# A change to a kernel

A Trainium2 kernel in raw Bass. Each change is traced through the code before it is run; then its result is given, and at the end why.

## The inputs

From the reference program:

~~~python
kernel_name = 'mk_adaln_d1_jaxref_r4_f4c4b8'
_drawn_inputs = setup_inputs
def setup_inputs(seed: int=0):
    np.random.seed(seed)
    _w = jnp.asarray
    def _L0_attn_setup():
        import jax, jax.numpy as jnp
        import numpy as np
        B, N, D_IN, D_OUT, H = (2, 512, 256, 256, 16)
        HEAD_DIM = D_OUT // H
        key = jax.random.key(seed)
        ks = jax.random.split(key, 8)
        s = 0.02
        return {'x': jax.random.normal(ks[0], (B, N, D_IN), dtype=jnp.float32), 'Wq': jax.random.normal(ks[1], (D_IN, D_OUT), dtype=jnp.float32) * s, 'Wk': jax.random.normal(ks[2], (D_IN, D_OUT), dtype=jnp.float32) * s, 'Wv': jax.random.normal(ks[3], (D_IN, D_OUT), dtype=jnp.float32) * s, 'Wo': jax.random.normal(ks[4], (D_OUT, D_OUT), dtype=jnp.float32) * s, 'bo': jnp.zeros((D_OUT,), dtype=jnp.float32), 'w': jax.random.uniform(ks[5], (H,), dtype=jnp.float32), 'v': jax.random.uniform(ks[6], (H,), dtype=jnp.float32)}
    _L0_attn_in = _L0_attn_setup()
    def _L0_ffn_setup():
        import jax, jax.numpy as jnp
        import numpy as np
        B, S, D = (4, 1024, 256)
        DD = 4 * D
        N_EXPERTS = 8
        CAPACITY = 1.0
        LN_EPS = 1e-05
        key = jax.random.key(seed)
        ks = jax.random.split(key, 8)
        s1 = 1.0 / np.sqrt(D)
        s2 = 1.0 / np.sqrt(DD)
        return {'x': jax.random.normal(ks[0], (B, S, D), jnp.float32), 'gate_w': jax.random.normal(ks[1], (N_EXPERTS, D), jnp.float32) * 0.02, 'ln_w': jnp.ones((D,), jnp.float32), 'ln_b': jnp.zeros((D,), jnp.float32), 'fc1s': jax.random.normal(ks[2], (N_EXPERTS, DD, D), jnp.float32) * s1, 'b1s': jax.random.normal(ks[3], (N_EXPERTS, DD), jnp.float32) * s1, 'fc2s': jax.random.normal(ks[4], (N_EXPERTS, D, DD), jnp.float32) * s2, 'b2s': jax.random.normal(ks[5], (N_EXPERTS, D), jnp.float32) * s2}
    _L0_ffn_in = _L0_ffn_setup()
    _L0_c = _w((lambda *s: np.random.randn(*s).astype(np.float32) * 0.05)(2, 256))
    _L0_wmod = _w((lambda *s: np.random.randn(*s).astype(np.float32) * 0.05)(256, 6 * 256) * 256 ** (-0.5))
    _d = {'L0_attn_x': _L0_attn_in['x'], 'L0_attn_Wq': _L0_attn_in['Wq'], 'L0_attn_Wk': _L0_attn_in['Wk'], 'L0_attn_Wv': _L0_attn_in['Wv'], 'L0_attn_Wo': _L0_attn_in['Wo'], 'L0_attn_bo': _L0_attn_in['bo'], 'L0_attn_w': _L0_attn_in['w'], 'L0_attn_v': _L0_attn_in['v'], 'L0_ffn_gate_w': _L0_ffn_in['gate_w'], 'L0_ffn_ln_w': _L0_ffn_in['ln_w'], 'L0_ffn_ln_b': _L0_ffn_in['ln_b'], 'L0_ffn_fc1s': _L0_ffn_in['fc1s'], 'L0_ffn_b1s': _L0_ffn_in['b1s'], 'L0_ffn_fc2s': _L0_ffn_in['fc2s'], 'L0_ffn_b2s': _L0_ffn_in['b2s'], 'L0_c': _L0_c, 'L0_wmod': _L0_wmod}
    _x0 = _d['L0_attn_x']
    _d['L0_attn_x'] = jax.random.normal(jax.random.fold_in(jax.random.key(seed), 1), (2, 2048, 256), dtype=_x0.dtype)
    del _x0
    return _d
def setup_inputs(seed=0):
    import zlib
    import numpy as np
    out = dict(_drawn_inputs(seed))
    spreads = {'L0_attn_bo': (0.0, 0.322), 'L0_ffn_ln_w': (1.0, 0.6), 'L0_ffn_ln_b': (0.0, 2.0)}
    factors = {'L0_attn_Wq': 8.0,
     'L0_attn_Wk': 8.0,
     'L0_attn_Wv': 8.0,
     'L0_attn_Wo': 8.0,
     'L0_attn_w': 8.0,
     'L0_attn_v': 8.0,
     'L0_ffn_b1s': 49.429,
     'L0_ffn_b2s': 64.0}
    for name, (base, spread) in spreads.items():
        noise = np.random.default_rng([zlib.crc32(name.encode()), seed]).standard_normal(out[name].shape)
        drawn = base * np.exp(spread * noise) if base else spread * noise
        out[name] = jnp.asarray(drawn.astype(out[name].dtype))
    for name, factor in factors.items():
        out[name] = (out[name] * factor).astype(out[name].dtype)
    return out
~~~

## The kernel

This version passes the check below. Parts that the changes do not touch are left out, as marked.

~~~python
from contextlib import ExitStack
import concourse.bass as bass
from concourse import mybir
F32 = mybir.dt.float32
BF16 = mybir.dt.bfloat16
I32 = mybir.dt.int32
U32 = mybir.dt.uint32
ALU = mybir.AluOpType
ACT = mybir.ActivationFunctionType
AX = mybir.AxisListType
P = 128
B, N, D = 2, 2048, 256
H = 16
HD = D // H
TOK = B * N
NT = TOK // P
BT = N // P
KC = D // P
E = 8
F = 4 * D
FC = F // P
CAP = TOK // E
EC = CAP // P
# ... lines 24 to 31 left out
C_ID, C_DIAG, C_FULL, C_SAME, C_BELOW, C_IOTA, C_TILE, C_ROW = (128 * i for i in range(8))
C_ROW = C_TILE + NT * E
C_W = C_ROW + NT * E
def adaln_block(nc, x, c_t, wmod, wq, wk, wv, wo, bo, dist_w, dist_v, gate_t, ln_w, ln_b,
                fc1_t, b1, fc2_t, b2, consts, out, debug=None):
    ctx = ExitStack()
    with ctx:
        def sb(name, shape, dt=F32):
            return ctx.enter_context(nc.sbuf_tensor(name, shape, dt))
        def ps(name, shape, dt=F32):
            return ctx.enter_context(nc.psum_tensor(name, shape, dt))
# ... lines 43 to 55 left out
        region_p = sb("region_p", [P, 2048])
# ... lines 57 to 64 left out
        same_expert = bconst[:, C_SAME:C_SAME + P]
        rows_before = bconst[:, C_BELOW:C_BELOW + P]
# ... lines 67 to 82 left out
        loaded = [ctx.enter_context(nc.semaphore("loaded0")), ctx.enter_context(nc.semaphore("loaded1"))]
# ... lines 84 to 94 left out
        with ExitStack() as st, nc.Block() as block:
            sem = lambda name: st.enter_context(nc.semaphore(name))
# ... lines 97 to 109 left out
            psum_xt = st.enter_context(nc.psum_tensor("psum_xt", [P, KC, GW], F32))
            psum_proj = st.enter_context(nc.psum_tensor("psum_proj", [P, PB, GW], F32))
            psum_rows = st.enter_context(nc.psum_tensor("psum_rows", [P, 2, D], F32))
            psum_val = st.enter_context(nc.psum_tensor("psum_val", [P, 2, 2, D], F32))
# ... lines 114 to 127 left out
            cs = st.enter_context(nc.sbuf_tensor("cs", [P, 4, KC, B], F32))
            dw_sb = st.enter_context(nc.sbuf_tensor("dw_sb", [P, 4], F32))
            bo_sb = st.enter_context(nc.sbuf_tensor("bo_sb", [P, D], F32))
            stats = st.enter_context(nc.sbuf_tensor("stats", [P, NT, 6], F32))
# ... lines 132 to 162 left out
            def _(pool):
                pool.dma_start(ident[:, :], consts[:, C_ID:C_ID + P]).then_inc(ld_ident, 16)
                for c in range(4):
                    if c:
                        pool.wait_ge(dist_iota, c)
                    nc.gpsimd.iota(dist[32 * c:32 * c + 32, :], [[-1, DQ]], base=N - 1 - c * DQ, channel_multiplier=0,
# ... lines 169 to 181 left out
                for u in range(4 * NG):
                    pool.wait_ge(part2, u + 1)
                    nc.gpsimd.tensor_tensor(parts[u % SPLITS][:, 2, :], rest[:, u % SPLITS, :], parts[u % SPLITS][:, 1, :],
                                            ALU.subtract).then_inc(part3, 1)
# ... lines 186 to 246 left out
            def _(dve):
                steps = [0]
                def step(ins):
                    steps[0] += 1
                    ins.then_inc(dve_step, 1)
                    dve.wait_ge(dve_step, steps[0])
                def silu():
# ... lines 254 to 256 left out
                    step(nc.vector.tensor_tensor(cs[:, 1, :, :], cs[:, 0, :, :], cs[:, 3, :, :], ALU.mult))
                    dve.sem_inc(silu_done, 1)
                    nc.vector.tensor_copy(silu_bc, cs[:, 1, :, :].unsqueeze(3).to_broadcast([P, KC, B, P])).then_inc(silu_done, 1)
                def distances():
                    dve.wait_ge(ld_dist, 32)
                    step(nc.vector.tensor_scalar(dw_sb[:, 3:4], dw_sb[:, 0:1], -1.0, None, ALU.mult))
# ... lines 263 to 274 left out
                def normed_tiles(g):
# ... lines 276 to 281 left out
                    for t in range(g * LN_GROUP, (g + 1) * LN_GROUP):
                        last = nc.vector.tensor_scalar(xn[:, t % 8, :], xs[:, t, :], moments[:, t, 0:1], rstd[:, t:t + 1],
                                                       ALU.subtract, ALU.mult)
                    last.then_inc(xn_done, 1)
                def transposed(g):
# ... lines 287 to 289 left out
                    nc.vector.tensor_scalar(ht[:, 1, g * GW:(g + 1) * GW], psum_xt[:, 1, :],
                                            modt[:, 3, g // (NG // B):g // (NG // B) + 1],
                                            modt[:, 1, g // (NG // B):g // (NG // B) + 1], ALU.mult, ALU.add).then_inc(ht1_done, 1)
                def remainder(u):
# ... lines 294 to 300 left out
                    nc.vector.tensor_tensor(a, b_, c_, ALU.subtract).then_inc(rest1, 1)
                def factors():
                    dve.wait_ge(dist_exp, 2)
                    step(nc.vector.tensor_scalar(dw_sb[:, 2:3], dw_sb[:, 2:3], 1.0, 1.0 / HD ** 0.5, ALU.add, ALU.mult))
                    step(nc.vector.tensor_scalar_add(dist, dist, 1.0))
                    step(nc.vector.reciprocal(dist, dist))
                    step(nc.vector.tensor_scalar(dist, dist, dw_sb[:, 2:3], None, ALU.mult))
                    nc.vector.memset(dist[96:P, N - 3 * DQ:DQ], 0.0).then_inc(dist_done, 1)
                def gate_rows(n):
# ... lines 310 to 312 left out
                    nc.vector.tensor_scalar(gtmp[:, 0, :], raw, 0.0, 2.0, ALU.is_ge, ALU.mult)
                    step(nc.vector.tensor_scalar(gtmp[:, 1, :], raw, -1.0, 0.25, ALU.mult, ALU.max))
# ... lines 315 to 320 left out
                    step(nc.vector.scalar_tensor_tensor(dst, gtmp[:, 0, :], -1.0, gtmp[:, 1, :], ALU.add, ALU.mult))
                    if i == 0:
                        dve.wait_ge(ld_rest, 16 * N_REST)
                        dve.wait_ge(ld_bo, 16)
                        for k in range(KC):
                            nc.vector.tensor_tensor(wo_gated[:, b, k, :], wo_sb[:, k, :], attn_gate[:, b, :], ALU.mult)
                        nc.vector.tensor_tensor(bo_gated[:, b, :], bo_sb[:, :], attn_gate[:, b, :], ALU.mult)
# ... lines 328 to 418 left out
def attention(nc, o):
    region_a, region_o, region_p = (o[k] for k in ("region_a", "region_o", "region_p"))
# ... lines 421 to 474 left out
    with ExitStack() as st, nc.Block() as block:
        sem = lambda name: st.enter_context(nc.semaphore(name))
# ... lines 477 to 484 left out
        score_ps = st.enter_context(nc.psum_tensor("score_ps", [P, SB, SW], F32))
        turn_ps = st.enter_context(nc.psum_tensor("turn_ps", [P, 2, 4 * P], F32))
        pv_ps = st.enter_context(nc.psum_tensor("pv_ps", [P, 2, 2 * P], F32))
        back_ps = st.enter_context(nc.psum_tensor("back_ps", [P, 4, P], F32))
        maxima = st.enter_context(nc.sbuf_tensor("maxima", [P, 5, NTL], F32))
        csum = st.enter_context(nc.sbuf_tensor("csum", [P, B, BT, HD + 1], F32))
        crec = st.enter_context(nc.sbuf_tensor("crec", [P, B, BT], F32))
# ... lines 492 to 660 left out
        def _(dve):
# ... lines 662 to 665 left out
            def scale(s, h):
# ... lines 667 to 688 left out
                nc.vector.tensor_tensor_reduce(out=row, in0=src, in1=factors[:, b, u0:u0 + (hi - lo) * P], scale=1.0,
                                               scalar=start, op0=ALU.mult, op1=ALU.max,
                                               accum_out=maxima[:, place, n:n + 1]).then_inc(scaled_x if act_s else scaled_y, 1)
            def shift(n, h):
# ... lines 693 to 696 left out
                nc.vector.tensor_scalar(row, row, 0.0, top(n), ALU.max, ALU.subtract).then_inc(shifted, 1)
            def emit(what, j, h):
# ... lines 699 to 703 left out
                elif what == "back":
                    b, c = j // 4, j % 4
                    dve.wait_ge(back_done, h * NC + (j + 1))
                    nc.vector.tensor_reduce(csum[:, b, 4 * c:4 * c + 4, :],
                                            back_ps[:, :, :].rearrange("p q (j r) -> p q r j", r=VW)[:, :, 0:HD + 1, :],
                                            AX.X, ALU.add).then_inc(summed, 1)
                else:
# ... lines 711 to 714 left out
                    ordered = [v.rearrange("p (m r w) d -> p r m w d", r=2, w=2)
                               for v in (csum[:, b, :, 0:HD], crec[:, b, :].unsqueeze(2).to_broadcast([P, BT, HD]))]
                    for r in range(2):
# ... lines 718 to 720 left out
                        nc.vector.tensor_tensor(dst, *parts, ALU.mult)
            over_heads(dve, emit, lead_in_tiles, tile_program)
        @block.gpsimd
        def _(pool):
            def emit(what, n, h):
# ... lines 726 to 730 left out
                if small(n):
                    wait_scaled(pool, n, h)
                    pool.sem_inc(passed_pool, 1)
                    row = rows[hi][:, lo * P:hi * P]
                    nc.gpsimd.tensor_scalar(row, row, 0.0, top(n), ALU.max, ALU.subtract).then_inc(shifted_small, 1)
                    pool.wait_ge(shifted_small, h * NSM + small_to[n])
                else:
                    pool.wait_ge(shifted, h * (NTL - NSM) + (n + 1 - small_to[n]))
                pool.sem_inc(passed_pool, 1)
                block = rows[hi][:, (hi - 1) * P:hi * P]
                nc.gpsimd.affine_select(out=block, in_=block, pattern=[[-1, P]], compare_op=ALU.is_ge, fill=MASKED,
                                        base=P - 1, channel_multiplier=-1).then_inc(masked, 1)
            def shift_x(n, lo, hi, h):
                wait_scaled(pool, n, h)
                pool.sem_inc(passed_pool, 1)
                nc.gpsimd.tensor_scalar(maxima[:, 4, n:n + 1], top(n), -1.0, 0.0, ALU.mult, ALU.add).then_inc(negated, 1)
                pool.wait_ge(negated, h * NXT + x_tiles_to[n])
                pool.sem_inc(passed_pool, 1)
                row = rows[hi][:, 0:lo * P]
                nc.gpsimd.tensor_scalar(row, row, maxima[:, 4, n:n + 1], 1.0, ALU.add, ALU.mult).then_inc(shifted_x, 1)
            over_heads(pool, emit, lead_in_tiles, tile_program)
def mixture(nc, o):
    g_ = lambda *names: [o[k] for k in names]
    x, out, normed, fc1_t, fc2_t, b2 = g_("x", "out", "normed", "fc1_t", "fc2_t", "b2")
    xs, context, ident, gates, gate_sb = g_("xs", "context", "ident", "gates", "gate_sb")
    wo_gated, bo_gated, lnw_sb, lnb_sb, b1_sb = g_("wo_gated", "bo_gated", "lnw_sb", "lnb_sb", "b1_sb")
    same_expert, rows_before, tile_of, row_of, iota_row = g_("same_expert", "rows_before", "tile_of", "row_of", "iota_row")
    region_a, region_v, region_s, region_t, region_o, region_p, region_x = g_(
        "region_a", "region_v", "region_s", "region_t", "region_o", "region_p", "region_x")
    GT = 4
    G = NT // GT
    GB = G // B
    T2 = NT // 2
# ... lines 764 to 770 stand in the diff
        xb_done, ctx_turned, ctxt_done, proj_done = sem("xb_done"), sem("ctx_turned"), sem("ctxt_done"), sem("proj_done")
        x2_done, rstd1_done, z_done, h2_done, rstd2_done = sem("x2_done"), sem("rstd1_done"), sem("z_done"), sem("h2_done"), sem("rstd2_done")
        h2_turned, h2t_done, gate_mm, gate_saved, gate_back, logits_done = (
            sem("h2_turned"), sem("h2t_done"), sem("gate_mm"), sem("gate_saved"), sem("gate_back"), sem("logits_done"))
        gbh_done, base_done, normed_done = sem("gbh_done"), sem("base_done"), sem("normed_done")
        st_out, st_normed, st_scores = sem("st_out"), sem("st_normed"), sem("st_scores")
        dve_step, cleared = sem("dve_step2"), sem("cleared2")
        centred, exped, scores_done, scores_turned = sem("centred"), sem("exped"), sem("scores_done"), sem("scores_turned")
        counted, totalled, places_done, places_turned = sem("counted"), sem("totalled"), sem("places_done"), sem("places_turned")
        onehot_done, tokens_mm, tokens_done, idx_moved = sem("onehot_done"), sem("tokens_mm"), sem("tokens_done"), sem("idx_moved")
        ld_weights, gathered = [sem("ld_weights0"), sem("ld_weights1")], [sem("gathered0"), sem("gathered1")]
        idx_copied, y_turned, yt_done = sem("idx_copied"), sem("y_turned"), sem("yt_done")
        fc1_mm, gelu_done, fc2_mm, o_done, scattered = sem("fc1_mm"), sem("gelu_done"), sem("fc2_mm"), sem("o_done"), sem("scattered")
        sum_done, kept_done, gw_step, bits_set = sem("sum_done"), sem("kept_done"), sem("gw_step"), sem("bits_set")
        var_done, sqrt_done = [sem("var1_done"), sem("var2_done")], [sem("sqrt1_done"), sem("sqrt2_done")]
        passed_pool = sem("passed_pool2")
        bank = [st.enter_context(nc.psum_tensor(f"bank{i}", [P, 512], F32)) for i in range(8)]
        ctx_ps, h2_ps, gate_ps, small_ps = bank[0:2], bank[2:4], bank[6], bank[7]
        proj_ps = [bank[4 + i][:, :].rearrange("p (t d) -> p t d", d=D) for i in range(2)]
        y_ps, fc1_ps, fc2_ps = bank[0:2], bank[2:4], bank[4:6]
        ctxt = region_s[:, 0:2048].rearrange("p (i k t) -> p i k t", i=2, k=KC)
        h2t = region_s[:, 2048:4096].rearrange("p (i k t) -> p i k t", i=2, k=KC)
        h2 = region_a[:, :].rearrange("p (t d) -> p t d", d=D)
        base = region_v[:, :].rearrange("p (t d) -> p t d", d=D)
        nrm = context
        stats = region_t[:, 0:NT * 6].rearrange("p (t s) -> p t s", s=6)
        mom = region_t[:, 192:192 + 2 * NT * 2].rearrange("p (l t s) -> p l t s", l=2, s=2)
        rst = region_t[:, 320:320 + 2 * NT].rearrange("p (l t) -> p l t", l=2)
        nmr = region_t[:, 384:384 + 2 * NT].rearrange("p (l t) -> p l t", l=2)
        gate_t_sb = region_t[:, 512:512 + 2 * P].rearrange("p (i t) -> p i t", i=2)
        scores = region_t[:, 1024:1024 + COLS].rearrange("p (h t e) -> p h t e", h=2, e=E)
        row_stat = region_t[:, 1280:1280 + 2 * NT].rearrange("p (i t) -> p i t", i=2)
# ... lines 803 to 811 stand in the diff
        place_i = region_p[:, 0:3 * COLS].bitcast(I32).rearrange("p (i c) -> p i c", i=3)
        high_hot = region_t[:, 2048:4096].bitcast(BF16).rearrange("p (r c) -> p r c", r=HIGH)
        low_hot = region_o[:, :].bitcast(BF16).rearrange("p (r c) -> p r c", r=LOW)
# ... lines 815 to 821 stand in the diff
        kept = st.enter_context(nc.sbuf_tensor("kept", [P, 2, B, EC], F32))
        w1_sb = [region_x[:, i * 4096:i * 4096 + 2048].rearrange("p (k f) -> p k f", k=KC) for i in range(2)]
        w2_sb = [region_x[:, i * 4096 + 2048:(i + 1) * 4096].rearrange("p (f d) -> p f d", d=D) for i in range(2)]
        hidden = region_a[:, 0:4096].rearrange("p (f t) -> p f t", f=FC)
        yt = region_a[:, 4096:6144].rearrange("p (i k t) -> p i k t", i=2, k=KC)
        o_sb = region_a[:, 6144:8192].rearrange("p (i c d) -> p i c d", i=2, c=EC)
# ... lines 828 to 833 stand in the diff
                emit(2 * n + 1, n, 1, True, True)
            emit(E - 2, E // 2 - 1, 0, True, False)
            emit(E - 1, E // 2 - 1, 1, False, False)
        def at(e, base=0):
            return bass.ds(e + base, 1) if not isinstance(e, int) else slice(e + base, e + base + 1)
        @block.sync
        def _(sp):
            XQ = NT // 4
            for i in range(4):
                sp.dma_start(xs[:, i * XQ:(i + 1) * XQ, :],
                             x[i * XQ * P:(i + 1) * XQ * P, :].rearrange("(t p) d -> p t d", p=P)).then_inc(ld_x[i], 16)
            for g in range(G):
                t0, t1 = g * GT, (g + 1) * GT
                sp.wait_ge(base_done, g + 1)
                sp.dma_start(out[t0 * P:t1 * P, :].rearrange("(t p) d -> p t d", p=P), base[:, t0:t1, :]).then_inc(st_out, 16)
                sp.wait_ge(normed_done, g + 1)
                sp.dma_start(normed[t0 * P:t1 * P, 0:D].rearrange("(t p) d -> p t d", p=P), nrm[:, t0:t1, :]).then_inc(st_normed, 16)
            def load(e, i):
                src = fc1_t[at(e), :, :]
                sp.dma_start(w1_sb[i], src.rearrange("o (k p) f -> p (o k) f", p=P)).then_inc(ld_weights[i], 16)
                src = fc2_t[at(e), :, :]
                sp.dma_start(w2_sb[i], src.rearrange("o (f p) d -> p (o f) d", p=P)).then_inc(ld_weights[i], 16)
                src = b2[at(e), :]
                sp.dma_start(b2_sb[:, i, :], bass.AP(tensor=src.tensor, offset=src.offset, ap=[[0, P], [1, D]])).then_inc(ld_weights[i], 16)
            sp.wait_ge(st_out, 16 * G)
            for i in range(2):
                load(i, i)
            sp.wait_ge(scores_done, 1)
            for half in range(2):
                sp.dma_start(normed[:, D:NW].rearrange("(t h p) e -> h p t e", h=2, p=P)[half], scores[:, half, :, :]).then_inc(st_scores, 16)
            sp.wait_ge(tokens_done, 1)
            for j in range(P // LOW):
                sp.dma_start(idx_all[j * LOW:(j + 1) * LOW, :, :], idx_low[:, :, j * EC:(j + 1) * EC]).then_inc(idx_moved, 16)
# ... lines 867 to 872 left out
        def _(pe):
            for s in range(G + 5):
# ... lines 875 to 889 left out
                        for k in range(KC):
                            last = nc.tensor.matmul(proj_ps[i // 2][:, i % 2, :], ctxt[:, g % 2, k, i * P:(i + 1) * P],
                                                    wo_gated[:, g // GB, k, :], start=(k == 0), stop=(k == KC - 1))
                    last.then_inc(proj_done, 1)
                if 0 <= s - 3 < G:
                    g = s - 3
                    pe.wait_ge(h2_done, g + 1)
                    for k in range(KC):
                        if g:
                            pe.wait_ge(h2t_done, KC * (g - 1) + k + 1)
                        for i in range(GT):
                            last = nc.tensor.transpose(h2_ps[k][:, i * P:(i + 1) * P], h2[:, g * GT + i, k * P:(k + 1) * P], ident[:, :])
                        last.then_inc(h2_turned, 1)
                if 0 <= s - 4 < G:
                    g = s - 4
                    pe.wait_ge(h2t_done, KC * (g + 1))
                    if g:
                        pe.wait_ge(gate_saved, g)
                    else:
                        pe.wait_ge(cleared, 1)
                    for k in range(KC):
                        for i in range(GT):
                            last = nc.tensor.matmul(gate_ps[32 * i:32 * i + E, 0:P], gate_sb[:, k, :],
                                                    h2t[:, g % 2, k, i * P:(i + 1) * P], start=(k == 0), stop=(k == KC - 1))
                    last.then_inc(gate_mm, 1)
                if 0 <= s - 5:
                    g = s - 5
                    pe.wait_ge(gate_saved, g + 1)
                    if g:
                        pe.wait_ge(logits_done, g)
                    nc.tensor.transpose(small_ps[:, 0:P], gate_t_sb[:, g % 2, :], ident[:, :]).then_inc(gate_back, 1)
            pe.wait_ge(scores_done, 1)
            for half in range(2):
# ... lines 923 to 934 stand in the diff
            last.then_inc(places_turned, 1)
            pe.wait_ge(onehot_done, 3)
            for e in range(E):
                for t in range(NT):
                    c = t * E + e
                    last = nc.tensor.matmul(bank[5][0:LOW, e * 2 * HIGH:(e + 1) * 2 * HIGH], low_hot[:, :, c],
                                            token_of[:, :, :, c], start=(t == 0), stop=(t == NT - 1))
                last.then_inc(tokens_mm, 1)
            def turn(n, i):
                pe.wait_ge(gathered[i], n * (16 * EC) + 16 * EC)
                for k in range(KC):
                    for c in range(EC):
                        last = nc.tensor.transpose(y_ps[k][:, c * P:(c + 1) * P], y_sb[:, i, c, k * P:(k + 1) * P], ident[:, :])
                    last.then_inc(y_turned, 1)
            def emit(e, n, i, ahead, gathers):
                pe.wait_ge(ld_weights[i], n * 48 + 48)
                pe.wait_ge(yt_done, e * KC + KC)
                for f in range(FC):
                    pe.wait_ge(gelu_done, e * FC + (f + 1))
                    for k in range(KC):
                        last = nc.tensor.matmul(fc1_ps[f % 2][:, :], w1_sb[i][:, k, f * P:(f + 1) * P], yt[:, i, k, :],
                                                start=(k == 0), stop=(k == KC - 1))
                    last.then_inc(fc1_mm, 1)
                if ahead:
                    turn(n + i, 1 - i)
                for c in range(EC):
                    pe.wait_ge(sum_done, e * EC + (c + 1))
                    for f in range(FC):
                        if c == 0 and f >= FC - 2:
                            pe.wait_ge(gelu_done, e * FC + (f + 3))
                        last = nc.tensor.matmul(fc2_ps[c % 2][:, 0:D], hidden[:, f, c * P:(c + 1) * P], w2_sb[i][:, f, :],
                                                start=(f == 0), stop=(f == FC - 1))
# ... lines 967 to 970 left out
        def _(act):
# ... lines 972 to 975 left out
            for s in range(G + 5):
# ... lines 977 to 993 left out
                if 0 <= s - 2 < G:
                    g = s - 2
                    act.wait_ge(rstd1_done, g + 1)
                    for t in range(g * GT, (g + 1) * GT):
                        last = nc.scalar.activation(h2[:, t, :], xs[:, t, :], ACT.Identity, bias=nmr[:, 0, t:t + 1], scale=rst[:, 0, t:t + 1])
                    last.then_inc(z_done, 1)
                if 0 <= s - 4 < G:
                    g = s - 4
                    act.wait_ge(gate_mm, g + 1)
                    if g >= 2:
                        act.wait_ge(gate_back, g - 1)
                    nc.scalar.copy(gate_t_sb[:, g % 2, :], gate_ps[:, 0:P]).then_inc(gate_saved, 1)
                if 0 <= s - 3 < G:
                    g = s - 3
                    act.wait_ge(rstd2_done, g + 1)
                    for t in range(g * GT, (g + 1) * GT):
                        last = nc.scalar.activation(nrm[:, t, :], h2[:, t, :], ACT.Identity, bias=nmr[:, 1, t:t + 1], scale=rst[:, 1, t:t + 1])
                    last.then_inc(normed_done, 1)
            act.wait_ge(centred, 1)
            nc.scalar.activation(scores[:, :, :, :], scores[:, :, :, :], ACT.Exp).then_inc(exped, 1)
            def emit(e, n, i, ahead, gathers):
                for f in range(FC):
                    act.wait_ge(fc1_mm, e * FC + (f + 1))
                    nc.scalar.activation(hidden[:, f, :], fc1_ps[f % 2][:, :], ACT.Gelu_apprx_tanh,
                                         bias=b1_sb[:, at(e), f].rearrange("p o -> p o")).then_inc(gelu_done, 1)
            over_experts(act, emit)
        @block.vector
        def _(dve):
            dve.sem_inc(sum_done, 2)
            steps = [0]
            def step(ins):
                steps[0] += 1
                ins.then_inc(dve_step, 1)
# ... lines 1027 to 1033 stand in the diff
                    last = nc.vector.bn_stats(stats[:, t, :], src[:, t, :])
                step(last)
                for t in range(t0, t1):
                    last = nc.vector.bn_aggr(mom[:, lvl, t, :], stats[:, t, :])
                step(last)
                nc.vector.tensor_scalar_add(rst[:, lvl, t0:t1], mom[:, lvl, t0:t1, 1], EPS).then_inc(var_done[lvl], 1)
            def rest_of_norm(lvl, g, done):
                t0, t1 = g * GT, (g + 1) * GT
                dve.wait_ge(sqrt_done[lvl], g + 1)
                step(nc.vector.reciprocal(rst[:, lvl, t0:t1], rst[:, lvl, t0:t1]))
                nc.vector.scalar_tensor_tensor(nmr[:, lvl, t0:t1], mom[:, lvl, t0:t1, 0], -1.0, rst[:, lvl, t0:t1], ALU.mult, ALU.mult).then_inc(done, 1)
            for s in range(G + 5):
                if 0 <= s - 2 < G:
                    rest_of_norm(0, s - 2, rstd1_done)
                if 0 <= s - 3 < G:
                    rest_of_norm(1, s - 3, rstd2_done)
                if 0 <= s - 1 < G:
                    g = s - 1
                    t0, t1 = g * GT, (g + 1) * GT
                    dve.wait_ge(proj_done, g + 1)
                    dve.wait_ge(xb_done, g + 1)
                    nc.vector.tensor_tensor(xs[:, t0:t0 + 2, :], xs[:, t0:t0 + 2, :], proj_ps[0], ALU.add)
                    nc.vector.tensor_tensor(xs[:, t0 + 2:t1, :], xs[:, t0 + 2:t1, :], proj_ps[1], ALU.add).then_inc(x2_done, 1)
                    dve.wait_ge(x2_done, g + 1)
                    norm(0, g, xs)
                if 0 <= s - 2 < G:
                    g = s - 2
                    b, t0, t1 = g // GB, g * GT, (g + 1) * GT
                    dve.wait_ge(z_done, g + 1)
                    step(nc.vector.tensor_tensor(h2[:, t0:t1, :], h2[:, t0:t1, :], gates[:, b, 1, :].unsqueeze(1).to_broadcast([P, GT, D]), ALU.mult))
                    nc.vector.tensor_tensor(h2[:, t0:t1, :], h2[:, t0:t1, :], gates[:, b, 0, :].unsqueeze(1).to_broadcast([P, GT, D]), ALU.add).then_inc(h2_done, 1)
                    dve.wait_ge(h2_done, g + 1)
                    norm(1, g, h2)
                if 0 <= s - 5:
                    g = s - 5
                    dve.wait_ge(gate_back, g + 1)
                    nc.vector.tensor_copy(scores[:, :, 2 * g:2 * g + 2, :].rearrange("p h t e -> p t h e"),
                                          small_ps[:, 0:P].rearrange("p (t h r) -> p t h r", t=2, h=2)[:, :, :, 0:E]).then_inc(logits_done, 1)
            dve.wait_ge(logits_done, G)
# ... lines 1073 to 1114 stand in the diff
            nc.vector.tensor_scalar(place_i[:, 1, :], place_i[:, 0, :], LOW.bit_length() - 1, None, ALU.arith_shift_right)
            step(nc.vector.tensor_scalar(place_i[:, 2, :], place_i[:, 0, :], LOW - 1, None, ALU.bitwise_and))
            nc.vector.tensor_copy(high, place_i[:, 1, :])
            step(nc.vector.tensor_scalar_add(low, place_i[:, 2, :], 1.0))
            for r in range(HIGH):
                last = nc.vector.tensor_scalar(high_hot[:, r, :], high, float(r + 1), None, ALU.is_equal)
            step(last)
            for i, part in enumerate((tile_of, row_of)):
                nc.vector.tensor_tensor(token_of[:, i, :, :], high_hot, part.unsqueeze(1).to_broadcast([P, HIGH, COLS]),
                                        ALU.mult).then_inc(onehot_done, 1)
            for r in range(LOW):
                last = nc.vector.tensor_scalar(low_hot[:, r, :], low, float(r + 1), None, ALU.is_equal)
            last.then_inc(onehot_done, 1)
            dve.wait_ge(tokens_mm, E)
            found_ps = bank[5][0:LOW, 0:E * 2 * HIGH].rearrange("p (e s r) -> p e s r", e=E, s=2)
            step(nc.vector.tensor_scalar(idx_f, found_ps[:, :, 0, :], float(P), None, ALU.mult))
            nc.vector.tensor_tensor(idx_low[:, :, :], idx_f, found_ps[:, :, 1, :], ALU.add).then_inc(tokens_done, 1)
            dve.wait_ge(idx_moved, 16 * (P // LOW))
            nc.vector.tensor_scalar(sides[:, 0, :, :], idx_all[:, :, :], float(N), None, ALU.is_lt)
            step(nc.vector.tensor_scalar(sides[:, 1, :, :], idx_all[:, :, :], float(N), None, ALU.is_ge))
            def normed_in(e, i):
                for k in range(KC):
                    dve.wait_ge(y_turned, e * KC + (k + 1))
                    nc.vector.tensor_scalar(yt[:, i, k, :], y_ps[k][:, :], lnw_sb[:, k:k + 1], lnb_sb[:, k:k + 1],
                                            ALU.mult, ALU.add).then_inc(yt_done, 1)
            def emit(e, n, i, ahead, gathers):
                dve.wait_ge(gathered[i], n * (16 * EC) + 16 * EC)
                for b in range(B):
                    last = nc.vector.tensor_tensor(kept[:, i, b, :], y_sb[:, i, :, at(e, D)].rearrange("p c o -> p (c o)"),
                                                   sides[:, b, at(e), :].rearrange("p o c -> p (o c)"), ALU.mult)
                last.then_inc(kept_done, 1)
                dve.wait_ge(kept_done, e + 1)
                for c in range(EC):
                    last = nc.vector.tensor_scalar(gw[:, c, :], gates[:, 0, 2, :], kept[:, i, 0, c:c + 1], None, ALU.mult)
                last.then_inc(gw_step, 1)
                dve.wait_ge(gw_step, e * 2 + 1)
                for c in range(EC):
                    last = nc.vector.scalar_tensor_tensor(gw[:, c, :], gates[:, 1, 2, :], kept[:, i, 1, c:c + 1], gw[:, c, :], ALU.mult, ALU.add)
                last.then_inc(gw_step, 1)
                if ahead:
                    normed_in(e + 1, 1 - i)
                for c in range(EC):
                    dve.wait_ge(fc2_mm, e * EC + (c + 1))
                    if c == 0:
                        dve.wait_ge(ld_weights[i], n * 48 + 48)
                    nc.vector.tensor_tensor(o_sb[:, i, c, :], fc2_ps[c % 2][:, 0:D], b2_sb[:, i, :], ALU.add).then_inc(sum_done, 1)
                    dve.wait_ge(sum_done, e * EC + (c + 3))
                    if c == 0:
                        dve.wait_ge(gw_step, e * 2 + 2)
                    nc.vector.tensor_tensor(o_sb[:, i, c, :], o_sb[:, i, c, :], gw[:, c, :], ALU.mult).then_inc(o_done, 1)
            normed_in(0, 0)
# ... lines 1166 to 1173 stand in the diff
                    t0, t1 = g * GT, (g + 1) * GT
                    if g % 2 == 0:
                        pool.wait_ge(ld_x[g // 2], 16)
                    nc.gpsimd.tensor_tensor(xs[:, t0:t1, :], xs[:, t0:t1, :], bo_gated[:, g // GB, :].unsqueeze(1).to_broadcast([P, GT, D]),
                                            ALU.add).then_inc(xb_done, 1)
                if s >= 3:
                    g = s - 3
                    t0, t1 = g * GT, (g + 1) * GT
                    pool.wait_ge(h2_done, g + 1)
                    nc.gpsimd.tensor_tensor(base[:, t0:t1, :], h2[:, t0:t1, :], gates[:, g // GB, 2, :].unsqueeze(1).to_broadcast([P, GT, D]),
                                            ALU.mult).then_inc(gbh_done, 1)
                    pool.wait_ge(gbh_done, g + 1)
                    nc.gpsimd.tensor_tensor(base[:, t0:t1, :], base[:, t0:t1, :], xs[:, t0:t1, :], ALU.add).then_inc(base_done, 1)
            def gather(e, i):
                nc.gpsimd.tensor_copy(idx_cur[:, i, :], idx_all[:, at(e), :].rearrange("p o c -> p (o c)")).then_inc(idx_copied, 1)
                pool.wait_ge(idx_copied, e + 1)
                pool.sem_inc(passed_pool, 1)
                for c in range(EC):
                    nc.gpsimd.indirect_dma_start(y_sb[:, i, c, :], None, normed,
                                                 bass.IndirectOffsetOnAxis(ap=idx_cur[:, i, c:c + 1], axis=0)).then_inc(gathered[i], 16)
            def emit(e, n, i, ahead, gathers):
                for c in range(EC):
                    pool.wait_ge(o_done, e * EC + (c + 1))
                    pool.sem_inc(passed_pool, 1)
                    nc.gpsimd.indirect_dma_start(out, bass.IndirectOffsetOnAxis(ap=idx_cur[:, i, c:c + 1], axis=0),
                                                 o_sb[:, i, c, :], None, compute_op=ALU.add).then_inc(scattered, 16)
                pool.wait_ge(scattered, e * (16 * EC) + 16 * EC)
                pool.sem_inc(passed_pool, 1)
                if gathers:
                    gather(e + 2, i)
            pool.wait_ge(idx_moved, 16 * (P // LOW))
            pool.wait_ge(st_normed, 16 * G)
            pool.wait_ge(st_scores, 32)
# ... lines 1207 to 1210 left out
def kernel(L0_attn_x, L0_attn_Wq, L0_attn_Wk, L0_attn_Wv, L0_attn_Wo, L0_attn_bo, L0_attn_w, L0_attn_v,
# ... lines 1212 to 1226 left out
    col = np.arange(NT * E)
    consts[:, C_TILE:C_TILE + NT * E] = (2 * (col // E % (NT // 2)) + col // (NT * E // 2))[None, :]
# ... lines 1229 to 1253 left out
~~~

## The check

Each version is built for the chip and then run in the instruction-level simulator with its race detector on. The run must end, and the outputs must be finite and agree with the reference within bounds. A version can fail by a data race, a semaphore race, a deadlock, NaN or inf, wrong values, a read of memory that it has not written, or a refusal by the build. The simulator fills memory that was never written with NaN and refuses most reads of bytes that still belong to an earlier tile.

## Change 1, to the kernel above

~~~diff
--- before.py
+++ after.py
@@ -764,7 +764,8 @@
     COLS = NT * E
     LOW = 32
     HIGH = CAP // LOW
-    BITS = 30
+    DIGITS = 15
+    TRIES = 3
     with ExitStack() as st, nc.Block() as block:
         sem = lambda name: st.enter_context(nc.semaphore(name))
         ld_x = [sem(f"ld_x2_{i}") for i in range(4)]
@@ -803,9 +804,11 @@
         def tokens(i):
             return region_p[:, i * 256:(i + 1) * 256]
         scores_t, above, equal, chosen, run, zeros, trash = (tokens(i) for i in range(7))
-        found = st.enter_context(nc.sbuf_tensor("found", [P, 4], I32))
-        bits = st.enter_context(nc.sbuf_tensor("bits", [P, BITS], I32))
-        count_b = st.enter_context(nc.sbuf_tensor("count_b", [P, 4], BF16))
+        found = st.enter_context(nc.sbuf_tensor("found", [P, 2 + 2 * TRIES], I32))
+        threshold, digit_found = found[:, 0:1], found[:, 1:2]
+        candidates, next_ones = found[:, 2:2 + TRIES], found[:, 2 + TRIES:2 + 2 * TRIES]
+        bits = st.enter_context(nc.sbuf_tensor("bits", [P, DIGITS, TRIES], I32))
+        count_b = st.enter_context(nc.sbuf_tensor("count_b", [P, 2 * TRIES + 4], BF16))
         count_f = st.enter_context(nc.sbuf_tensor("count_f", [P, 4], F32))
         high = region_t[:, 1536:1536 + COLS // 2].bitcast(BF16)
         low = region_t[:, 1664:1664 + COLS // 2].bitcast(BF16)
@@ -815,7 +818,7 @@
         token_of = region_s[:, :].bitcast(BF16).rearrange("p (s r c) -> p s r c", r=HIGH, s=2)
         idx_low = st.enter_context(nc.sbuf_tensor("idx_low", [LOW, E, HIGH], U32))
         idx_f = region_t[0:LOW, 1792:1792 + E * HIGH].rearrange("p (e r) -> p e r", e=E)
-        powers = st.enter_context(nc.sbuf_tensor("powers", [P, BITS], I32))
+        powers = st.enter_context(nc.sbuf_tensor("powers", [P, DIGITS, TRIES], I32))
         idx_all = st.enter_context(nc.sbuf_tensor("idx_all", [P, E, EC], U32))
         idx_cur = st.enter_context(nc.sbuf_tensor("idx_cur", [P, 2, EC], U32))
         sides = st.enter_context(nc.sbuf_tensor("sides", [P, B, E, EC], F32))
@@ -828,6 +831,9 @@
         y_sb = region_v[:, 0:2 * EC * NW].rearrange("p (i c w) -> p i c w", i=2, c=EC)
         b2_sb = region_v[:, 4096:4096 + 2 * D].rearrange("p (i d) -> p i d", i=2)
         gw = region_v[:, 5120:5120 + EC * D].rearrange("p (c d) -> p c d", c=EC)
+        ABOVE, EQUAL, CHOSEN = (2 * TRIES + m for m in range(3))
+        def tries(i):
+            return slice(i % 2 * TRIES, (i % 2 + 1) * TRIES)
         def over_experts(eng, emit):
             with eng.Fori(0, E // 2 - 1) as n:
                 emit(2 * n, n, 0, True, True)
@@ -923,12 +929,14 @@
                 last = nc.tensor.transpose(small_ps[:, half * P:(half + 1) * P],
                                            scores[:, half, :, :].rearrange("p t e -> p (t e)"), ident[:, :])
             last.then_inc(scores_turned, 1)
-            for i in range(BITS + 1):
+            for i in range(DIGITS + 1):
                 pe.wait_ge(counted, i + 1)
-                nc.tensor.matmul(gate_ps[:, i % 2:i % 2 + 1], same_expert, count_b[:, i % 2:i % 2 + 1], start=True, stop=True).then_inc(totalled, 1)
+                cols = tries(i) if i < DIGITS else slice(ABOVE, ABOVE + 1)
+                nc.tensor.matmul(gate_ps[:, cols], same_expert, count_b[:, cols], start=True, stop=True).then_inc(totalled, 1)
             for i in range(2):
-                pe.wait_ge(counted, BITS + 2 + i)
-                nc.tensor.matmul(gate_ps[:, 2 + i:3 + i], rows_before, count_b[:, 2 + i:3 + i], start=True, stop=True).then_inc(totalled, 1)
+                pe.wait_ge(counted, DIGITS + 2 + i)
+                col = (EQUAL, CHOSEN)[i]
+                nc.tensor.matmul(gate_ps[:, col:col + 1], rows_before, count_b[:, col:col + 1], start=True, stop=True).then_inc(totalled, 1)
             pe.wait_ge(places_done, 1)
             for half in range(2):
                 last = nc.tensor.transpose(small_ps[:, half * P:(half + 1) * P], chosen[:, half * P:(half + 1) * P], ident[:, :])
@@ -1027,7 +1035,7 @@
                 dve.wait_ge(dve_step, steps[0])
             nc.vector.memset(gate_ps[:, :], 0.0).then_inc(cleared, 1)
             dve.wait_ge(bits_set, 2)
-            nc.vector.tensor_tensor(bits[:, :], bits[:, :], powers[:, :], ALU.logical_shift_left)
+            nc.vector.tensor_tensor(bits[:, :, :], bits[:, :, :], powers[:, :, :], ALU.logical_shift_left)
             def norm(lvl, g, src):
                 t0, t1 = g * GT, (g + 1) * GT
                 for t in range(t0, t1):
@@ -1073,42 +1081,47 @@
             every = scores[:, :, :, :].rearrange("p h t e -> p (h t) e")
             step(nc.vector.tensor_reduce(row_stat[:, 0, :], every, AX.X, ALU.max))
             nc.vector.tensor_tensor(every, every, row_stat[:, 0, :].unsqueeze(2).to_broadcast([P, NT, E]), ALU.subtract).then_inc(centred, 1)
-            nc.vector.memset(found[:, 0:1], 0)
+            nc.vector.memset(threshold, 0)
             nc.vector.memset(zeros, 0.0)
             dve.wait_ge(exped, 1)
             step(nc.vector.tensor_reduce(row_stat[:, 0, :], every, AX.X, ALU.add))
             step(nc.vector.reciprocal(row_stat[:, 1, :], row_stat[:, 0, :]))
             nc.vector.tensor_tensor(every, every, row_stat[:, 1, :].unsqueeze(2).to_broadcast([P, NT, E]), ALU.mult).then_inc(scores_done, 1)
-            step(nc.vector.tensor_copy(found[:, 1:2], bits[:, BITS - 1:BITS]))
+            step(nc.vector.tensor_copy(candidates, bits[:, DIGITS - 1, :]))
             dve.wait_ge(scores_turned, 1)
             step(nc.vector.tensor_copy(scores_t, small_ps[:, 0:2 * P]))
-            for i in range(BITS):
-                bit = BITS - 1 - i
-                nc.vector.tensor_scalar(trash, scores_t, found[:, 1:2].bitcast(F32), None, ALU.is_ge, ALU.add,
-                                        accum_out=count_b[:, i % 2:i % 2 + 1]).then_inc(counted, 1)
+            for i in range(DIGITS):
+                digit = DIGITS - 1 - i
+                for c in range(TRIES):
+                    at_c = tries(i).start + c
+                    last = nc.vector.tensor_scalar((above, equal, run)[c], scores_t, candidates[:, c:c + 1].bitcast(F32), None, ALU.is_ge, ALU.add,
+                                                   accum_out=count_b[:, at_c:at_c + 1])
+                last.then_inc(counted, 1)
                 if i:
-                    step(nc.vector.tensor_tensor(found[:, 0:1], found[:, 0:1], found[:, 2:3], ALU.bitwise_or))
-                if bit:
-                    nc.vector.tensor_tensor(found[:, 3:4], found[:, 0:1], bits[:, bit - 1:bit], ALU.bitwise_or)
+                    step(nc.vector.tensor_tensor(threshold, threshold, digit_found, ALU.bitwise_or))
+                if digit:
+                    nc.vector.tensor_tensor(next_ones, bits[:, digit - 1, :], threshold.to_broadcast([P, TRIES]), ALU.bitwise_or)
                 dve.wait_ge(totalled, i + 1)
-                step(nc.vector.tensor_scalar(found[:, 2:3], gate_ps[:, i % 2:i % 2 + 1], float(CAP), float(1 << bit), ALU.is_ge, ALU.mult))
-                if bit:
-                    step(nc.vector.tensor_tensor(found[:, 1:2], found[:, 3:4], found[:, 2:3], ALU.bitwise_or))
-            step(nc.vector.tensor_tensor(found[:, 0:1], found[:, 0:1], found[:, 2:3], ALU.bitwise_or))
-            threshold = found[:, 0:1].bitcast(F32)
-            nc.vector.tensor_scalar(above, scores_t, threshold, None, ALU.is_gt, ALU.add, accum_out=count_b[:, BITS % 2:BITS % 2 + 1]).then_inc(counted, 1)
-            nc.vector.tensor_scalar(equal, scores_t, threshold, None, ALU.is_equal, ALU.add, accum_out=count_b[:, 2:3]).then_inc(counted, 1)
-            dve.wait_ge(counted, BITS + 2)
+                step(nc.vector.tensor_scalar(count_f[:, 0:TRIES], gate_ps[:, tries(i)], float(CAP), None, ALU.is_ge, ALU.add,
+                                             accum_out=count_f[:, TRIES:TRIES + 1]))
+                step(nc.vector.tensor_scalar(digit_found, count_f[:, TRIES:TRIES + 1], float(1 << 2 * digit), None, ALU.mult))
+                if digit:
+                    step(nc.vector.tensor_tensor(candidates, next_ones, digit_found.to_broadcast([P, TRIES]), ALU.bitwise_or))
+            step(nc.vector.tensor_tensor(threshold, threshold, digit_found, ALU.bitwise_or))
+            threshold_f = threshold.bitcast(F32)
+            nc.vector.tensor_scalar(above, scores_t, threshold_f, None, ALU.is_gt, ALU.add, accum_out=count_b[:, ABOVE:ABOVE + 1]).then_inc(counted, 1)
+            nc.vector.tensor_scalar(equal, scores_t, threshold_f, None, ALU.is_equal, ALU.add, accum_out=count_b[:, EQUAL:EQUAL + 1]).then_inc(counted, 1)
+            dve.wait_ge(counted, DIGITS + 2)
             step(nc.vector.tensor_tensor_scan(run, equal, zeros, 0.0, ALU.add, ALU.add))
-            dve.wait_ge(totalled, BITS + 2)
-            step(nc.vector.tensor_scalar(count_f[:, 0:1], gate_ps[:, BITS % 2:BITS % 2 + 1], -1.0, float(CAP), ALU.mult, ALU.add))
-            step(nc.vector.tensor_tensor(count_f[:, 0:1], count_f[:, 0:1], gate_ps[:, 2:3], ALU.subtract))
+            dve.wait_ge(totalled, DIGITS + 2)
+            step(nc.vector.tensor_scalar(count_f[:, 0:1], gate_ps[:, ABOVE:ABOVE + 1], -1.0, float(CAP), ALU.mult, ALU.add))
+            step(nc.vector.tensor_tensor(count_f[:, 0:1], count_f[:, 0:1], gate_ps[:, EQUAL:EQUAL + 1], ALU.subtract))
             step(nc.vector.scalar_tensor_tensor(equal, run, count_f[:, 0:1], equal, ALU.is_le, ALU.mult))
             step(nc.vector.tensor_tensor(above, above, equal, ALU.add))
-            nc.vector.tensor_scalar(trash, above, 1.0, None, ALU.mult, ALU.add, accum_out=count_b[:, 3:4]).then_inc(counted, 1)
+            nc.vector.tensor_scalar(trash, above, 1.0, None, ALU.mult, ALU.add, accum_out=count_b[:, CHOSEN:CHOSEN + 1]).then_inc(counted, 1)
             step(nc.vector.tensor_tensor_scan(run, above, zeros, 0.0, ALU.add, ALU.add))
-            dve.wait_ge(totalled, BITS + 3)
-            step(nc.vector.tensor_copy(count_f[:, 1:2], gate_ps[:, 3:4]))
+            dve.wait_ge(totalled, DIGITS + 3)
+            step(nc.vector.tensor_copy(count_f[:, 1:2], gate_ps[:, CHOSEN:CHOSEN + 1]))
             nc.vector.scalar_tensor_tensor(chosen, run, count_f[:, 1:2], above, ALU.add, ALU.mult).then_inc(places_done, 1)
             dve.wait_ge(places_turned, 1)
             step(nc.vector.tensor_scalar(place_i[:, 0, :], small_ps[:, 0:2 * P], float(LOW - 1), None, ALU.add))
@@ -1166,8 +1179,8 @@
             over_experts(dve, emit)
         @block.gpsimd
         def _(pool):
-            nc.gpsimd.memset(bits[:, :], 1).then_inc(bits_set, 1)
-            nc.gpsimd.iota(powers[:, :], [[1, BITS]], base=0, channel_multiplier=0).then_inc(bits_set, 1)
+            nc.gpsimd.iota(bits[:, :, :], [[0, DIGITS], [1, TRIES]], base=1, channel_multiplier=0).then_inc(bits_set, 1)
+            nc.gpsimd.iota(powers[:, :, :], [[2, DIGITS], [0, TRIES]], base=0, channel_multiplier=0).then_inc(bits_set, 1)
             for s in range(G + 3):
                 if s < G:
                     g = s
~~~

### Trace

1. Hunks in the diff's order.
 - Constants: `BITS = 30` becomes `DIGITS = 15`, `TRIES = 3`.
 - SBUF: `found` becomes [P, 8] I32 with named slices, `bits` and `powers` become [P, 15, 3], and `count_b` becomes 10 bf16 columns.
 - Helpers: `ABOVE, EQUAL, CHOSEN` are 6, 7, 8, and `tries(i)` gives 0:3 or 3:6.
 - PE: 16 count matmuls, then two over `rows_before`, into new columns of `gate_ps` (bank 6).
 - DVE prologue: the shift runs over three dimensions.
 - DVE search: three comparisons per digit, a sum over passes, new semaphore targets.
 - Pool: two iotas replace a memset and an iota, both on `bits_set`.

2. Initial values. `[[0, DIGITS], [1, TRIES]], base=1` gives 1, 2, 3 in every row of `bits`. `[[2, DIGITS], [0, TRIES]]` gives 2d across row d of `powers`. Both iotas are on Pool, write int32 SBUF, and each adds 1. DVE waits for `bits_set` at 2, so neither can be missed. After the shift, row 0 is 1, 2, 3, row 7 is 2^14 times those, and row 14 is 2^28 times those. The largest is 0x30000000, inside int32. `tensor_copy(candidates, bits[:, DIGITS - 1, :])` may pass through fp32, yet each value has at most two significant bits and is exact. Many stepped instructions separate the shift from this copy.

3. Is 30 bits still the right range? Scores are softmax values, at most 1.0 = 0x3F800000, below 2^30. Fifteen base-4 digits cover bits 0 to 29. A candidate never exceeds 0x3FFFFFFF, a finite float below 2, so no NaN pattern enters a comparison.

4. First trip, i=0, digit 14. Columns 0, 1, 2 of `count_b` receive the counts, with elementwise results going to `above`, `equal`, `run`. Only the third instruction increments `counted`. Could PE read columns 0 or 1 early? The Trainium skill's PSUM page states that VectorE's queue is strict FIFO, and its VectorE page that the next op does not start until the pipeline empties. A held-back visibility hazard is described there for a following same-engine reader, whereas PE reads only after the third op completes. The two earlier columns are covered by PE's wait for the third instruction's increment.
 PE waits for `counted` 1 and writes `gate_ps[:, 0:3]`. The branch `if i` is skipped. `next_ones` becomes row 13 OR `threshold`, whose memset to 0 preceded several stepped instructions. DVE waits for `totalled` 1, sums passes into `count_f[:, 3:4]`, and steps. `digit_found` is that sum times 2^28, and steps. `candidates` is `next_ones | digit_found`, and steps.

5. Is the count of passes the digit? The candidates ascend as 1, 2, 3 times 4^digit over a common prefix, and positive floats order as their bit patterns. The number of tokens at or above a candidate cannot grow with it, so passes are a prefix: 0 to 3 equals the largest passing digit. The product is 0 to 3 times a power of four, exact in fp32 and in int32. The OR with the lower digits overlaps no bits.

6. Middle trip, i=7, digit 7. Columns 3:6. Matmul 5 read these columns of `count_b` and wrote those of `gate_ps`. Trip 5 waited for `totalled` 6, closing the reuse. The step `threshold | digit_found` takes in digit 8, whose write was stepped in trip 6. `next_ones` then reads the updated threshold after that wait. Its own visibility to the candidates OR is covered by the two stepped instructions between them. The old `next_ones` was consumed by a stepped OR, so overwriting is ordered. `digit_found` is overwritten only after both ORs that read it have stepped.

7. Last trip, i=14, digit 0. Columns 0:3, `totalled` 15. Both `if digit` bodies are skipped, so `bits[:, -1, :]` is never touched. The final OR adds digit 0 and steps. No stale `candidates` is used afterwards.

8. Semaphore totals. `counted`: 15, then ABOVE 16, EQUAL 17, CHOSEN 18. PE waits for i+1 up to 16, then `DIGITS + 2 + i`, 17 and 18. `totalled`: 16 after the loop, then 17 and 18. DVE waits for 17 before reading columns 6 and 7, and 18 before column 8. Every target has exactly one reaching increment, and no cycle appears.

9. PSUM bank 6. While DVE reads `gate_ps[:, tries(i)]`, can PE write the bank? PE's next matmul needs a `counted` issued after the trip's stepped reads. ABOVE and EQUAL finish before DVE's reads at 17; matmul 18 needs a count issued after those reads step. `start=True` for EQUAL clears bits but, per the Trainium skill's PSUM page, leaves data, so column 6 survives. All matmuls are single-shot, with no partial sum to lose.

10. Precision and operands. Each partition of `scores_t` holds 256 tokens, so a bf16 count reaches at most 256, exact. Matmul operands remain bf16 with an fp32 PSUM result. A bf16 column starting at byte 6 meets element alignment. The sum over `gate_ps` has one PSUM input and an fp32 accumulator output in SBUF, and its elementwise output `count_f[:, 0:3]` does not meet column 3. Bitwise ORs have all-int32 operands; the broadcast input repeats a size-1 dimension, legal for a read.

11. Do the new scratch targets destroy live data? `above`, `equal`, `run` are tokens 1, 2, 4 of `region_p`; `scores_t` is 0, `zeros` is 5. Nothing reads 1, 2 or 4 before the post-loop definitions replace them. `equal` is scanned only after `counted` 17, and `run` is stepped. `place_i` covers tokens 0 to 2 and starts after `places_turned`.

12. Names and space. The old local `threshold` became `threshold_f`, so Python keeps `threshold` as the outer slice and raises no unbound local. The generator for ABOVE reads `TRIES` from the enclosing function. No printed use of `BITS` remains. `count_f` columns 0 and 1 are rewritten before later reads. Growth is under 200 bytes per partition; the total cannot be formed from the printed lines.

13. Weighing. Ranges, digit arithmetic, double buffering and totals all close. The riskiest new access is PE's read of three `count_b` columns after one increment, closed by `last.then_inc(counted, 1)` on an in-order engine. A residual chance lies in builder treatment of the zero-step iota and `threshold.to_broadcast`. The forecast is that the version passes.

Verdict before the run: it passes the check (chance of passing: 88 in 100).

### Result

The version passed the check.

## Why change 1 passed

A near version failed with a data race:

~~~text
RaceCondition: Single-core race (core 0)
WRITE(region_p) without proper synchronization with prior op WRITE(region_p) which is DVE instruction #3580, but this WRITE is only synchronized with DVE instructions through #3579.
Prior Instruction I-8355 : DVE TensorScalarPtr wait:S[dve_step2]>=61 out=[dt.float32@region_p_set+1536:[[2048, 128], [1, 256]], dt.bfloat16@count_b_set:[[10, 128], [1, 1]]] in=[dt.float32@region_p_set:[[2048, 128], [1, 256]], dt.float32@found_set+2:[[8, 128], [1, 1]]] op0=AluOpType.is_ge reverse0=False op1=AluOpType.add reverse1=False apply_transpose=False is_tensor_scalar_addr=False is_scalar_tensor_tensor=False is_tensor_tensor_scan=False negate_second_output=False 
[cut]
~~~

From that version to this one:

~~~diff
--- before.py
+++ after.py
@@ -1095,5 +1095,5 @@
                 for c in range(TRIES):
                     at_c = tries(i).start + c
-                    last = nc.vector.tensor_scalar(trash, scores_t, candidates[:, c:c + 1].bitcast(F32), None, ALU.is_ge, ALU.add,
+                    last = nc.vector.tensor_scalar((above, equal, run)[c], scores_t, candidates[:, c:c + 1].bitcast(F32), None, ALU.is_ge, ALU.add,
                                                    accum_out=count_b[:, at_c:at_c + 1])
                 last.then_inc(counted, 1)
~~~

The easiest break was the elementwise output of three comparisons issued back to back, with no `step` between them. Only the last carries `.then_inc(counted, 1)`.

The passing line writes `(above, equal, run)[c]`, so within one digit the three 256-column outputs lie in different tokens of `region_p`. The near version wrote `trash` for all of them.

Its message names a write at `region_p_set+1536`, which is token 6, `trash`. That prior write reads `found_set+2`, candidate column 0, so it is the comparison with `c` equal to 0. The reported later WRITE is not printed; likely it is the one with `c` equal to 1. It was synchronized with DVE only through #3579, while the prior write was #3580.

The deciding rule comes from the message: the checker wants a wait between two DVE writes of the same bytes, and queue order alone does not satisfy it.

Between digits the three buffers are reused. There the `step(...)` calls after `dve.wait_ge(totalled, i + 1)` wait on later DVE instructions, which covers the earlier comparisons. After the last digit, the steps in the final trip and `step(nc.vector.tensor_tensor(threshold, threshold, digit_found, ALU.bitwise_or))` do the same before `above` and `equal` are rewritten.

The trace in hindsight. The forecast was right, but the trace never tested the hazard that the near run exposed. Step 4 lists the three separate outputs and step 11 checks only whether they destroy live data; neither asks about a repeated write within one digit.

Step 4 is false in "the next op does not start until the pipeline empties". The Trainium skill's VectorE page adds that a next op that is not held starts earlier, and by its model these comparisons, all starting at partition 0, are not held by one another.

The result settles for the checker that one increment on the third comparison covers PE's read of three `count_b` columns, and that the build takes the zero-step iotas and the broadcast. Timing on a chip is not run.

To carry over. When one instruction becomes several back-to-back DVE instructions with only the last one signalled, check every output of each, discarded elementwise outputs included, for bytes written twice without a wait between.
